# A change to a kernel

A Trainium2 kernel in raw Bass. Each change is traced through the code before it is run; then its result is given, and at the end why.

## The inputs

From the reference program:

~~~python
kernel_name = 'mk_adaln_d2_jaxref_r8_059e0f'
~~~

The reference program's inputs, by name, type and shape:

~~~text
L0_attn_x: float32 [1, 2048, 128]
L0_attn_norm_g: float32 [128]
L0_attn_norm_b: float32 [128]
L0_attn_qw: float32 [128, 128]
L0_attn_kw: float32 [128, 128]
L0_attn_vw: float32 [128, 128]
L0_attn_ow: float32 [128, 128]
L0_attn_ob: float32 [128]
L0_attn_ffn_norm_g: float32 [128]
L0_attn_ffn_norm_b: float32 [128]
L0_attn_w1: float32 [256, 128]
L0_attn_b1: float32 [256]
L0_attn_w2: float32 [128, 256]
L0_attn_b2: float32 [128]
L0_ffn_w_router: float32 [128, 8]
L0_ffn_w1: float32 [8, 128, 512]
L0_ffn_b1: float32 [8, 512]
L0_ffn_w2: float32 [8, 512, 128]
L0_ffn_b2: float32 [8, 128]
L0_c: float32 [1, 128]
L0_wmod: float32 [128, 768]
L1_attn_W_in: float32 [512, 128]
L1_attn_conv_w: float32 [256, 1, 4]
L1_attn_conv_b: float32 [256]
L1_attn_A_log: float32 [256, 16]
L1_attn_W_dt: float32 [256, 64]
L1_attn_b_dt: float32 [256]
L1_attn_W_B: float32 [16, 128]
L1_attn_W_C: float32 [16, 128]
L1_attn_W_out: float32 [128, 256]
L1_ffn_w_freq_real: float32 [128, 128]
L1_ffn_w_freq_imag: float32 [128, 128]
L1_ffn_bias: float32 [128]
L1_c: float32 [1, 128]
L1_wmod: float32 [128, 768]
~~~

## The kernel

This version passes the check below. Parts that the changes do not touch are left out, as marked.

~~~python
from contextlib import ExitStack
import numpy as np
import concourse.bass as bass
from concourse import mybir
ALU = mybir.AluOpType
# ... lines 6 to 11 stand in the diff
D = 128
TC = 512
NC = T // TC
NJ = TC // P
HEADS = 16
DH = D // HEADS
E = 8
HID = 512
NK = HID // P
NS = 16
DI = 256
ND = DI // P
TAPS = 4
# ... lines 25 to 30 stand in the diff
COL = {n: i for i, n in enumerate(COLS)}
def build(nc, a, out):
    ctx = ExitStack()
    with ctx:
        def sb(name, shape, dt=F32):
            return ctx.enter_context(nc.sbuf_tensor(name, shape, dt))
        def ps(name):
            return ctx.enter_context(nc.psum_tensor(name, [P, TC], F32))
        def sem(name):
            return ctx.enter_context(nc.semaphore(name))
        cols = sb("cols", [P, len(COLS)])
        ident = sb("ident", [P, P])
        tie = sb("tie", [P, E, E])
        sel = sb("sel", [96, 2 * NS], BF16)
        w_router = sb("w_router", [P, E])
        w_e1 = sb("w_e1", [P, E, HID])
        w_e2 = sb("w_e2", [P, E * NK, P])
        b_e1 = sb("b_e1", [P, E * NK])
        b_e2 = sb("b_e2", [P, NJ, P])
# ... lines 50 to 52 left out
        w_out = sb("w_out", [P, ND, P])
# ... lines 54 to 57 left out
        gates = sb("gates", [P, 4, P])
        mhalf = sb("mhalf", [P, NJ])
        X = sb("X", [P, NC * NJ, D])
# ... lines 61 to 64 left out
        ln_x = sb("ln_x", [P, NJ, D])
        wts = sb("wts", [P, 2, P])
        wT = sb("wT", [P, P])
        early = ExitStack()
        def sbe(name, shape, dt=F32):
            return early.enter_context(nc.sbuf_tensor(name, shape, dt))
        ones = sbe("ones", [P, 8])
        group_avg = sbe("group_avg", [P, P])
# ... lines 73 to 79 stand in the diff
        w_mod = sbe("w_mod", [P, 2, 6 * P])
        w_freq = sbe("w_freq", [P, 2, P])
        g_freq = sbe("g_freq", [P, 2, P])
        silu_c = sbe("silu_c", [P, 2])
        silu_cb = sbe("silu_cb", [P, 2, P])
        gate_t = sbe("gate_t", [P, 2, P])
        diag_ga = sbe("diag_ga", [P, P])
        hT = sbe("hT", [P, NC, TC])
        gn_st = sbe("gn_st", [P, NC, 6])
        gn_mv = sbe("gn_mv", [P, 2])
        gn_me = sbe("gn_me", [P, 2])
        gn_g = sbe("gn_g", [P, 2])
        gn_ve = sbe("gn_ve", [P, 1])
# ... lines 93 to 98 stand in the diff
        rnm = sbe("rnm", [P, 2 * NJ])
# ... lines 100 to 108 stand in the diff
        h3T = sb("h3T", [P, TC])
        h4T = h3T
        gel = sb("gel", [P, 2 * NK, TC])
        lg = sb("lg", [P, NJ, E])
        ex = sb("ex", [P, NJ, E])
        pr = sb("pr", [P, NJ, E])
        s4 = sb("s4", [P, 3, NJ])
        cmp_ = sb("cmp", [P, 2, NJ * E, E])
        rank = sb("rank", [P, NJ, E])
# ... lines 118 to 133 left out
        xc = sb("xc", [P, ND, TC])
        dt = sb("dt", [P, 2 * ND, TC])
        u = sb("u", [P, 2 * ND, TC])
        BCf = sb("BCf", [96, TC])
        P1 = sb("P1", [96, TC], BF16)
        ST = sb("ST", [96, 2, TC], BF16)
# ... lines 140 to 147 stand in the diff
        def half_of(t, c):
            return t[:, ND * (c % 2):ND * (c % 2) + ND, :]
        def col(n):
            return cols[:, COL[n]:COL[n] + 1]
        names = """ld_small ld_attn ld_ffn ld_moe ld_mam
# ... lines 153 to 159 stand in the diff
            mam_st0 mam_st mam_Bs mam_uo mam_Cs mam_zo mam_zs mam_bB mam_bC mam_ub mam_dA mam_sc mam_z mam_y mam_y2 mam_o mam_x
# ... lines 161 to 167 stand in the diff
                c, at = p // NP, 2 * (p % NP) + o
                head, tail, front = c + 2, c - 1, c + 1
                if 0 <= tail:
                    yield from {1: [("gate", tail)], 2: [("project", tail), ("ln_stats", tail)],
                                3: [("ln_apply", tail, 2)], 4: [("fft", tail)]}.get(at, [])
                if 0 < head < NC:
# ... lines 174 to 184 left out
            yield from [("total", NC * NP - 1), ("gate", NC - 1), ("project", NC - 1), ("ln_stats", NC - 1),
                        ("ln_apply", NC - 1, 2), ("fft", NC - 1)]
        @block.sync
        def _(sp):
            sp.dma_start(cols[:, :], a["cols"]).then_inc(s["ld_small"], 16)
            xv = a["x"].rearrange("(c j p) d -> c p j d", c=NC, j=NJ)
            for c in range(NC):
# ... lines 192 to 198 stand in the diff
            sp.dma_start(w_f2[:, :, :], a["w_f2"]).then_inc(s["ld_ffn"], 16)
            sp.dma_start(w_router[:, :], a["w_router"]).then_inc(s["ld_moe"], 16)
            sp.dma_start(w_e1[:, :, :], a["w_e1"]).then_inc(s["ld_moe"], 16)
            sp.dma_start(w_e2[:, :, :], a["w_e2"]).then_inc(s["ld_moe"], 16)
            sp.dma_start(b_e1[:, :], a["b_e1"]).then_inc(s["ld_moe"], 16)
            sp.dma_start(b_e2[:, :, :], a["b_e2"]).then_inc(s["ld_moe"], 16)
            for n, t in (("w_in", w_in), ("w_dt", w_dt), ("w_bc", w_bc), ("w_out", w_out), ("a_log", a_neg),
                         ("w_freq", w_freq), ("part_row", part_row), ("tie", tie), ("dft", dft)):
                sp.dma_start(t[:], a[n]).then_inc(s["ld_mam"], 16)
            ov = out.rearrange("(c j p) d -> c p j d", c=NC, j=NJ)
            for c in range(NC):
                sp.wait_ge(s["fft_x"], c + 1)
                sp.dma_start(ov[c], outb[:, c % 2, :, :]).then_inc(s[f"out_done{c % 2}"], 16)
            for p_ in range(2):
                sp.wait_ge(s[f"out_done{p_}"], 16 * (NC // 2))
        @block.gpsimd
        def _(pool):
            chain = [0]
            def link(ins):
                ins.then_inc(s["pool_chain"], 1)
                chain[0] += 1
                pool.wait_ge(s["pool_chain"], chain[0])
            L = [0]
            def ln():
                pool.wait_ge(s["ln_stats"], L[0] + 1)
                link(pool.tensor_scalar(ln_ve[:, :], ln_mv[:, :, 1], EPS, None, ALU.add))
# ... lines 225 to 229 left out
            def odd_input(p):
# ... lines 231 to 235 left out
                h = slice(2 * (p % 2), 2 * (p % 2) + 2)
                pool.tensor_tensor(UBo[:, h, :], half_of(u, c), Bsb[:, p % 2:p % 2 + 1, :].to_broadcast([P, ND, TC]),
                                   ALU.mult).then_inc(s["mam_uo"], 1)
            def odd_output(p):
# ... lines 240 to 243 left out
                pool.tensor_tensor(Zod[:, :, :], Hs[:, 2:4, :], Csb[:, p % 2:p % 2 + 1, :].to_broadcast([P, ND, TC]),
                                   ALU.mult).then_inc(s["mam_zo"], 1)
# ... lines 246 to 248 left out
                    pool.wait_ge(s["mam_y"], p - 1)
                h = slice(2 * (p % 2), 2 * (p % 2) + 2)
                pool.tensor_tensor(ZS[:, h, :], Zev[:, h, :], Zod[:, :, :], ALU.add).then_inc(s["mam_zs"], 1)
            link(pool.memset(mhalf[:, :], -0.5))
            pool.memset(ones[:, :], 1.0).then_inc(s["set_pool"], 1)
# ... lines 254 to 267 stand in the diff
                    ln()
                elif stage == "half" and k[0] == 1:
                    p = c
                    if 0 <= p + 1 < NC * NP and (p + 1) % NP:
                        odd_input(p + 1)
# ... lines 273 to 276 left out
                elif stage == "rows":
                    st = ST[:, c % 2, :]
                    pool.wait_ge(s["mam_st0"], c + 1)
                    link(pool.tensor_tensor(st[32:64, :], BCf[32:64, :], st[32:64, :], ALU.subtract))
                    link(pool.tensor_tensor(P1[64:96, :], BCf[64:96, :], st[64:96, :], ALU.subtract))
                    link(pool.tensor_tensor(BCf[64:96, :], BCf[64:96, :], st[64:96, :], ALU.subtract))
                    pool.tensor_tensor(st[64:96, :], BCf[64:96, :], P1[64:96, :], ALU.subtract).then_inc(s["mam_st"], 1)
                    pool.wait_ge(s["mam_st"], c + 1)
                elif stage == "fft":
# ... lines 286 to 288 left out
                    pool.tensor_tensor(XB[:, :, :], X[:, c * NJ:(c + 1) * NJ, :], bias_row[:, None, :].to_broadcast([P, NJ, D]),
                                       ALU.add).then_inc(s["fft_b"], 1)
        @block.vector
        def _(vec):
            chain = [0]
            L = [0]
            def link(ins):
                ins.then_inc(s["vec_chain"], 1)
                chain[0] += 1
                vec.wait_ge(s["vec_chain"], chain[0])
            def sig(ins, name, count):
                ins.then_inc(s[name], 1)
                vec.wait_ge(s[name], count)
            def ln_stats(c):
# ... lines 303 to 305 left out
                link(ins)
# ... lines 307 to 309 left out
            def ln_apply(c):
# ... lines 311 to 315 left out
                for j in range(NJ):
                    vec.tensor_scalar(ln_x[:, j, :], Xc[:, j, :], ln_mv[:, j, 0:1], ln_rs[:, j:j + 1],
                                      ALU.subtract, ALU.mult).then_inc(s["ln_xn"], 1)
                L[0] += 1
            def gn(g, gamma, beta):
                link(vec.bn_aggr(gn_mv[:, :], gn_st[:, :, :].rearrange("p c k -> p (c k)")))
                vec.tensor_copy(gn_me[:, 0:1], gn_mv[:, 0:1])
                vec.scalar_tensor_tensor(gn_me[:, 1:2], gn_mv[:, 0:1], gn_mv[:, 0:1], gn_mv[:, 1:2],
                                         ALU.mult, ALU.add).then_inc(s["gn_m"], 1)
                vec.wait_ge(s["gn_mm"], g + 1)
                link(vec.tensor_copy(gn_g[:, :], pO[:, 0:2]))
                link(vec.scalar_tensor_tensor(gn_ve[:, :], gn_g[:, 0:1], gn_g[:, 0:1], gn_g[:, 1:2],
                                              ALU.mult, ALU.subtract))
                vec.tensor_scalar(gn_ve[:, :], gn_ve[:, :], -1.0, EPS, ALU.mult, ALU.add).then_inc(s["gn_v"], 1)
                vec.wait_ge(s["gn_r"], g + 1)
                link(vec.tensor_tensor(gn_sb[:, 0:1], gn_rs[:, :], col(gamma), ALU.mult))
                link(vec.scalar_tensor_tensor(gn_sb[:, 1:2], gn_g[:, 0:1], gn_sb[:, 0:1], col(beta),
                                              ALU.mult, ALU.subtract))
                vec.tensor_scalar(gn_sb[:, 1:2], gn_sb[:, 1:2], -1.0, None, ALU.mult).then_inc(s["gn_ready"], 1)
            vec.wait_ge(s["silu_c_ready"], 1)
# ... lines 336 to 341 stand in the diff
                link(vec.tensor_copy(gates[:, 2 * l:2 * l + 2, :], pO[:, 0:256].rearrange("p (g d) -> p g d", g=2)))
                g = gates[:, 2 * l:2 * l + 2, :]
                link(vec.tensor_scalar(gate_t[:, :, :], g, 0.0, 2.0, ALU.is_ge, ALU.mult))
                link(vec.scalar_tensor_tensor(g, g, -1.0, g, ALU.mult, ALU.max))
                link(vec.tensor_scalar(g, g, 0.25, None, ALU.max))
                link(vec.scalar_tensor_tensor(g, gate_t[:, :, :], -1.0, g, ALU.add, ALU.mult))
                mc = mods[:, 4 * l:4 * l + 4].rearrange("p (a b) -> p a b", b=2)[:, :, 1]
                ins = vec.tensor_scalar(mc, mc, 1.0, None, ALU.add)
                if l == 0:
                    link(ins)
                    vec.wait_ge(s["ld_small"], 16 * NSM)
                    vec.tensor_tensor(diag_ga[:, :], ident[:, :], gates[:, 0, :], ALU.mult).then_inc(s["set_dve"], 1)
                else:
                    link(ins)
                    vec.tensor_tensor(bias_row[:, :], bias_row[:, :], gates[:, 3, :], ALU.mult).then_inc(s["set_dve"], 1)
            for c in range(NC):
                vec.wait_ge(ld_x[c], 16)
                ln_stats(c)
                ln_apply(c)
                if c:
                    vec.wait_ge(s["ln_evac"], c)
                    vec.bn_stats(gn_st[:, c - 1, :], hT[:, c - 1, :])
# ... lines 364 to 392 stand in the diff
                Xc = X[:, c * NJ:(c + 1) * NJ, :]
                sig(vec.tensor_tensor(Xc, Xc, j4([pB, pC][c % 2][:, :]), ALU.add), "ffn_x1", c + 1)
            for c in range(NC):
                vec.wait_ge(s["ffn_o"], c + 1)
                if c >= 2:
                    vec.wait_ge(s["ffn_tok"], c - 1)
                vec.scalar_tensor_tensor(x3T[:, c % 2, :], pY[c % 2][:, :], col("b2"), hT[:, c, :], ALU.add,
                                         ALU.add).then_inc(s["ffn_x3"], 1)
# ... lines 401 to 403 left out
            def route(c):
                vec.wait_ge(s["moe_rt"], c + 1)
                logits = pT[:, 0:NJ * E].rearrange("p (j e) -> p j e", j=NJ)
                mx, sm, rs = (s4[:, k, :] for k in range(3))
                def over(v):
                    return v[:, :, None].to_broadcast([P, NJ, E])
                link(vec.tensor_reduce(mx, logits, AX.X, ALU.max))
                vec.tensor_tensor(lg[:, :, :], logits, over(mx), ALU.subtract).then_inc(s["moe_lg"], 1)
                vec.wait_ge(s["moe_ex"], c + 1)
                link(vec.tensor_reduce(sm, ex[:, :, :], AX.X, ALU.add))
                link(vec.reciprocal(rs, sm))
                link(vec.tensor_tensor(pr[:, :, :], ex[:, :, :], over(rs), ALU.mult))
                flat = pr[:, :, :].rearrange("p j e -> p (j e)")
                mine = flat[:, :, None].to_broadcast([P, NJ * E, E])
                for j in range(NJ):
                    rows = slice(j * E, (j + 1) * E)
                    others = pr[:, j:j + 1, :].to_broadcast([P, E, E])
                    vec.tensor_tensor(cmp_[:, 0, rows, :], others, mine[:, rows, :], ALU.is_gt)
                    link(vec.tensor_tensor(cmp_[:, 1, rows, :], others, mine[:, rows, :], ALU.is_equal))
                    link(vec.tensor_tensor(cmp_[:, 1, rows, :], cmp_[:, 1, rows, :], tie[:, :, :], ALU.mult))
                link(vec.tensor_tensor(cmp_[:, 0, :, :], cmp_[:, 0, :, :], cmp_[:, 1, :, :], ALU.add))
                link(vec.tensor_reduce(rank[:, :, :].rearrange("p j e -> p (j e)"), cmp_[:, 0, :, :], AX.X, ALU.add))
                sig(vec.scalar_tensor_tensor(wts[:, c % 2, 0:NJ * E], rank[:, :, :].rearrange("p j e -> p (j e)"), 2.0, flat,
                                             ALU.is_lt, ALU.mult), "moe_w", c + 1)
            def weigh(c):
                vec.wait_ge(s["moe_bias"], c + 1)
                Xc = X[:, c * NJ:(c + 1) * NJ, :]
                sig(vec.tensor_tensor(Xc, Xc, j4(pT[:, :]), ALU.add), "moe_xb", c + 1)
            def moe_acc(g):
                c, e = divmod(g, E)
                vec.wait_ge(s["moe_g2"], NK * (g + 1))
                for j in range(NJ):
                    Xj = X[:, c * NJ + j, :]
                    ins = vec.scalar_tensor_tensor(Xj, pO[:, j * P:(j + 1) * P], wts[:, c % 2, j * E + e:j * E + e + 1], Xj,
                                                   ALU.mult, ALU.add)
                sig(ins, "moe_acc", g + 1)
            def conv(c):
                vec.wait_ge(s["mam_xr"], 2 * c + 2)
                for k in range(TAPS):
                    for d in range(ND):
# ... lines 444 to 446 left out
                        else:
                            ins = vec.scalar_tensor_tensor(cv[:, d, :], xr[:, d, k:k + TC], w, cv[:, d, :], ALU.mult, ALU.add)
# ... lines 449 to 494 left out
            def gate(c):
                vec.wait_ge(s["mam_y"], NS // 2 * (c + 1))
                for d in range(ND):
                    vec.tensor_tensor(y2[:, d, :], pY[d][:, :], half_of(gz, c)[:, d, :], ALU.mult).then_inc(s["mam_y2"], 1)
            def project(c):
                vec.wait_ge(s["mam_o"], c + 1)
                Xc = X[:, c * NJ:(c + 1) * NJ, :]
                sig(vec.tensor_tensor(Xc, Xc, j4(pT[:, :]), ALU.add), "mam_x", c + 1)
# ... lines 503 to 509 left out
            vec.tensor_copy(g_freq[:, 0, :], pH0[:, 0:P]).then_inc(s["fr_sb"], 1)
            vec.tensor_copy(g_freq[:, 1, :], pH1[:, 0:P]).then_inc(s["fr_sb"], 1)
            vec.wait_ge(s["exp_A"], 1)
            vec.tensor_scalar(a_neg[:, :, :], a_neg[:, :, :], -1.0, None, ALU.mult)
            vec.wait_ge(s["fft_mm"], 1)
            link(vec.scalar_tensor_tensor(w_fft[:, :], pH0[:, 0:P], 1.0 / D, gates[:, 3, :], ALU.mult, ALU.mult))
            vec.memset(xr[:, :, 0:TAPS - 1], 0.0).then_inc(s["mam_hist"], 1)
            for stage, c, *k in later_stages():
                if stage == "ln_stats":
                    ln_stats(c)
                elif stage == "ln_apply":
                    ln_apply(c)
                elif stage == "half":
                    half(c, *k)
                elif stage == "dt_part":
                    conv(c)
                elif stage in ("route", "weigh", "step", "gate", "project", "fft"):
                    {"route": route, "weigh": weigh, "step": step, "gate": gate, "project": project,
                     "fft": fft}[stage](c)
        @block.scalar
        def _(act):
            chain = [0]
            L = [0]
            def link(ins):
                ins.then_inc(s["act_chain"], 1)
                chain[0] += 1
                act.wait_ge(s["act_chain"], chain[0])
            act.dma_start(w_mod[:, 0, :], a["w_mod0"]).then_inc(s["ld_small"], 16)
            act.dma_start(group_avg[:, :], a["group_avg"]).then_inc(s["ld_small"], 16)
            act.dma_start(bias_row[:, :], a["fft_bias"].to_broadcast([P, P])).then_inc(s["ld_small"], 16)
            act.dma_start(w_mod[:, 1, :], a["w_mod1"]).then_inc(s["ld_small"], 16)
            act.wait_ge(s["ld_small"], 16 * NSM)
            nc.scalar.activation(silu_c[:, :], cols[:, COL["c0"]:COL["c0"] + 2], ACT.Silu).then_inc(s["silu_c_ready"], 1)
            def ln(dest, m):
                act.wait_ge(s["ln_tr"], L[0] + 1)
                nc.scalar.activation(dest, pT[:, :], ACT.Identity, bias=mods[:, m:m + 1],
                                     scale=mods[:, m + 1:m + 2]).then_inc(s["ln_evac"], 1)
                L[0] += 1
            act.wait_ge(s["set_dve"], 2)
            for c in range(NC):
                ln(hT[:, c, :], 0)
# ... lines 551 to 573 stand in the diff
                    xn_of(1, c + 1)
                for m in range(2):
                    act.wait_ge(s["ffn_h"], 2 * c + m + 1)
                    if c >= 2:
                        act.wait_ge(s["ffn_o"], c - 1)
                    nc.scalar.activation(h1[:, 2 * (c % 2) + m, :], pH[m][:, :], ACT.Silu,
                                         bias=col(f"b1_{m}")).then_inc(s["ffn_silu"], 1)
# ... lines 581 to 583 left out
            def turn(c):
                act.wait_ge(s["moe_wt"], c + 1)
                nc.scalar.copy(wT[:, :], pT[:, P:2 * P]).then_inc(s["moe_wts"], 1)
            def x_part(c):
                act.wait_ge(s["mam_hist"], c + 1)
                for d in range(ND):
                    act.wait_ge(s["mam_xz"], 4 * c + d + 1)
                    nc.scalar.copy(xr[:, d, TAPS - 1:TC + TAPS - 1], pH[d][:, :]).then_inc(s["mam_xr"], 1)
            def rows(c):
# ... lines 593 to 595 left out
                nc.scalar.copy(BCf[:, :], pT[0:96, :]).then_inc(s["mam_bcs"], 1)
                act.wait_ge(s["mam_bcs"], c + 1)
                nc.scalar.copy(ST[:, c % 2, :], BCf[:, :]).then_inc(s["mam_st0"], 1)
            def dt_part(c):
                v_ = half_of(dt, c)
                for d in range(ND):
                    act.wait_ge(s["mam_dtp"], 2 * c + d + 1)
                    nc.scalar.activation(v_[:, d, :], pH[d][:, :], ACT.Identity,
                                         bias=col(f"b_dt{d}")).then_inc(s["mam_v"], 1)
            def z_part(c):
                for d in range(ND):
                    act.wait_ge(s["mam_xz"], 4 * c + 3 + d)
                    nc.scalar.activation(half_of(gz, c)[:, d, :], pH[d][:, :], ACT.Silu).then_inc(s["mam_gz"], 1)
# ... lines 609 to 619 left out
            def hidden(g, ks):
                for k in ks:
# ... lines 622 to 624 left out
                    if n >= 2 * NK:
                        act.wait_ge(s["moe_g2"], n - 2 * NK + 1)
                    nc.scalar.activation(gel[:, n % (2 * NK), :], pH[n % 2][:, :], ACT.Gelu_apprx_tanh,
                                         bias=b_e1[:, NK * e + k:NK * e + k + 1]).then_inc(s["moe_g"], 1)
# ... lines 629 to 638 left out
            def odd_row(p):
# ... lines 640 to 642 left out
                nc.scalar.copy(Csb[:, p % 2, :], pC[:, :]).then_inc(s["mam_Cs"], 1)
            def odd_input_row(p):
# ... lines 645 to 647 left out
                nc.scalar.copy(Bsb[:, p % 2, :], pB[:, :]).then_inc(s["mam_Bs"], 1)
# ... lines 649 to 663 left out
            act.wait_ge(s["ld_mam"], 16 * NMA)
            nc.scalar.activation(a_neg[:, :, :], a_neg[:, :, :], ACT.Exp).then_inc(s["exp_A"], 1)
            for stage, c, *k in later_stages():
# ... lines 667 to 670 left out
                elif stage in ("route", "turn", "x_part", "rows", "dt_part", "z_part"):
                    {"route": route, "turn": turn, "x_part": x_part, "rows": rows, "dt_part": dt_part,
                     "z_part": z_part}[stage](c)
        @block.tensor
        def _(pe):
            mm = nc.tensor.matmul
# ... lines 677 to 679 left out
            def use(bank, free, count):
                if bank in held:
                    pe.wait_ge(s[held[bank][0]], held[bank][1])
                held[bank] = (free, count)
            def ln():
                use("pT", "ln_evac", L[0] + 1)
                pe.wait_ge(s["ln_xn"], NJ * (L[0] + 1))
                for j in range(NJ):
                    ins = nc.tensor.transpose(pT[:, j * P:(j + 1) * P], ln_x[:, j, :], ident[:, :])
                ins.then_inc(s["ln_tr"], 1)
                L[0] += 1
            def gn(g):
                pe.wait_ge(s["gn_m"], g + 1)
                mm(pO[:, 0:2], group_avg[:, :], gn_me[:, :], start=True, stop=True).then_inc(s["gn_mm"], 1)
            pe.wait_ge(s["ld_small"], 16 * NSM)
            pe.wait_ge(s["set_cb"], 2)
            for l in range(2):
                def wm(k):
                    return w_mod[:, l, k * P:(k + 1) * P]
                if l:
                    pe.wait_ge(s["set_dve"], 1)
                for i, k in enumerate((0, 1, 3, 4)):
                    mm(pT[:, i:i + 1], wm(k), silu_c[:, l:l + 1], start=True, stop=True)
                for i, k in enumerate((2, 5)):
                    ins = mm(pO[:, i * P:(i + 1) * P], silu_cb[:, l, :], wm(k), start=True, stop=True)
                    ins.then_inc(s["mod_mm"], 1)
            pe.wait_ge(s["set_dve"], 2)
            for c in range(NC):
                ln()
# ... lines 709 to 748 stand in the diff
                pe.wait_ge(s["ffn_x3"], c + 1)
                if c >= 2:
                    pe.wait_ge(s["ffn_x1"], c - 1)
                for j in range(NJ):
                    ins = mm([pB, pC][c % 2][:, j * P:(j + 1) * P], x3T[:, c % 2, j * P:(j + 1) * P], diag_ga[:, :],
                             start=True, stop=True)
                ins.then_inc(s["ffn_tok"], 1)
            for c in range(NC):
                pe.wait_ge(s["xn_ready"], NC + c + 1)
                for m in range(2):
                    if c:
                        pe.wait_ge(s["ffn_silu"], 2 * c + m - 1)
                    mm(pH[m][:, :], w_f1[:, m, :], xn[:, c % 2, :], start=True, stop=True).then_inc(s["ffn_h"], 1)
                if c:
                    ffn_tok(c - 1)
                for m in range(2):
# ... lines 765 to 767 left out
                    ins = mm(pY[c % 2][:, :], w_f2[:, m, :], h1[:, 2 * (c % 2) + m, :], start=(m == 0), stop=(m == 1))
                ins.then_inc(s["ffn_o"], 1)
            ffn_tok(NC - 1)
            pe.wait_ge(s["ld_mam"], 16 * NMA)
            pe.wait_ge(s["ffn_silu"], 2 * NC)
            for k in range(2):
                mm(pH[k][:, 0:P], w_freq[:, k, :], dft[:, 0, :], start=True, stop=False)
                mm(pH[k][:, 0:P], w_freq[:, 1 - k, :], dft[:, 1 + k, :], start=False, stop=True).then_inc(s["fr_mm"], 1)
            pe.wait_ge(s["fr_sb"], 2)
            mm(pH0[:, 0:P], g_freq[:, 0, :], dft[:, 0, :], start=True, stop=False)
            mm(pH0[:, 0:P], g_freq[:, 1, :], dft[:, 2, :], start=False, stop=True).then_inc(s["fft_mm"], 1)
# ... lines 779 to 785 stand in the diff
                for j in range(NJ):
                    ins = mm(pT[:, j * E:(j + 1) * E], h[:, j * P:(j + 1) * P], w_router[:, :], start=True, stop=True)
                ins.then_inc(s["moe_rt"], 1)
            def turn(c):
                use("pT", "moe_wts", c + 1)
                nc.tensor.transpose(pT[:, P:2 * P], wts[:, c % 2, :], ident[:, :]).then_inc(s["moe_wt"], 1)
            def weigh(c):
                use("pT", "moe_xb", c + 1)
                for j in range(NJ):
                    ins = mm(pT[:, j * P:(j + 1) * P], wT[:, :], b_e2[:, j, :], start=True, stop=True)
                ins.then_inc(s["moe_bias"], 1)
            def up(g, k):
                n = NK * g + k
                use(n % 2, "moe_g", n + 1)
                mm(pH[n % 2][:, :], w_e1[:, g % E, k * P:(k + 1) * P], h2T[:, g // E % 2, :],
                   start=True, stop=True).then_inc(s["moe_h"], 1)
            def down(g, k):
                n = NK * g + k
# ... lines 804 to 806 left out
                for j in range(NJ):
                    ins = mm(pO[:, j * P:(j + 1) * P], gel[:, n % (2 * NK), j * P:(j + 1) * P], w_e2[:, NK * (g % E) + k, :],
                             start=(k == 0 and j == 0), stop=(k == NK - 1 and j == NJ - 1), skip_group_check=True)
                ins.then_inc(s["moe_g2"], 1)
            def half(p, o):
                g = p + AHEAD
                if g < NC * E:
# ... lines 814 to 819 left out
                if 0 < g <= NC * E:
# ... lines 821 to 827 left out
            def x_part(c):
                pe.wait_ge(s["ln_evac"], L3[0])
                for d in range(ND):
                    use(d, "mam_xr", 2 * c + d + 1)
                    mm(pH[d][:, :], w_in[:, d, :], h3T[:, :], start=True, stop=True).then_inc(s["mam_xz"], 1)
            def rows(c):
                use("pT", "mam_bcs", c + 1)
                mm(pT[0:96, :], w_bc[:, :], h3T[:, :], start=True, stop=True).then_inc(s["mam_bc"], 1)
            def dt_part(c):
                for d in range(ND):
                    use(d, "mam_v", 2 * c + d + 1)
                    mm(pH[d][:, :], w_dt[:, d, :], h3T[:, :], start=True, stop=True).then_inc(s["mam_dtp"], 1)
            def z_part(c):
                for d in range(ND):
                    use(d, "mam_gz", 2 * c + d + 1)
                    mm(pH[d][:, :], w_in[:, ND + d, :], h3T[:, :], start=True, stop=True).then_inc(s["mam_xz"], 1)
            def row_b(p, o):
# ... lines 845 to 852 left out
                mm(pB[:, :], sel[:, 2 * k + o:2 * k + o + 1].to_broadcast([96, P]), ST[:, c % 2, :], start=True, stop=True).then_inc(s["mam_bB"], 1)
            def row_c(m):
# ... lines 855 to 859 left out
                mm(pC[:, :], sel[:, NS + n:NS + n + 1].to_broadcast([96, P]), ST[:, c % 2, :], start=True, stop=True).then_inc(s["mam_bC"], 1)
# ... lines 861 to 868 left out
            def project(c):
                pe.wait_ge(s["mam_y2"], 2 * c + 2)
                use("pT", "mam_x", c + 1)
                for j in range(NJ):
                    for d in range(ND):
                        ins = mm(pT[:, j * P:(j + 1) * P], y2[:, d, j * P:(j + 1) * P], w_out[:, d, :],
                                 start=(d == 0), stop=(d == 1))
                ins.then_inc(s["mam_o"], 1)
            def fft(c):
                use("pT", "fft_x", c + 1)
                for j in range(NJ):
                    ins = mm(pT[:, j * P:(j + 1) * P], h4T[:, j * P:(j + 1) * P], w_fft[:, :], start=True, stop=True)
                ins.then_inc(s["fft_o"], 1)
            for stage, c, *k in later_stages():
                if stage == "ln_apply":
# ... lines 884 to 886 left out
                elif stage == "half":
                    half(c, *k)
                elif stage in ("route", "turn", "weigh", "x_part", "rows", "dt_part", "z_part", "total", "project", "fft"):
                    {"route": route, "turn": turn, "weigh": weigh, "x_part": x_part, "rows": rows, "dt_part": dt_part,
                     "z_part": z_part, "total": total, "project": project, "fft": fft}[stage](c)
def constants():
    n = np.arange(D)
    turn = 2 * np.pi * (np.outer(n, n) % D) / D
    dft = np.stack([np.cos(turn), np.sin(turn), -np.sin(turn)], 1).astype(np.float32)
    group = (n[:, None] // DH == n[None, :] // DH).astype(np.float32) / DH
    tie = np.broadcast_to((np.arange(E)[None, :] < np.arange(E)[:, None]).astype(np.float32), (P, E, E))
    m = np.arange(96) % 32
    part_row = (m[:, None] == np.arange(2 * NS)[None, :]).astype(np.float32)
    gam = np.float32(1.0) - np.exp(np.linspace(np.log(1 / 32), np.log(1 / 512), HEADS).astype(np.float32))
    return {"dft": dft, "group_avg": group, "tie": np.ascontiguousarray(tie), "part_row": part_row,
            "ident": np.eye(P, dtype=np.float32), "gamma": np.repeat(gam.astype(np.float32), DH)}
def kernel(**inputs):
    import concourse.bacc as bacc
    from concourse.bass_utils import run_bass_kernel_spmd
    v = {k: np.asarray(x) for k, x in inputs.items()}
    k = constants()
    def tiles(w, n):
        return w.reshape(w.shape[0], n, -1)
# ... lines 910 to 916 stand in the diff
        "b1_0": v["L0_attn_b1"][:P], "b1_1": v["L0_attn_b1"][P:], "b2": v["L0_attn_b2"],
        "conv_b0": v["L1_attn_conv_b"][:P], "conv_b1": v["L1_attn_conv_b"][P:],
        "b_dt0": v["L1_attn_b_dt"][:P], "b_dt1": v["L1_attn_b_dt"][P:],
        "c0": v["L0_c"][0], "c1": v["L1_c"][0], "gamma": k["gamma"],
    }
# ... lines 922 to 924 left out
    w_dt = np.zeros((P, DI), np.float32)
    w_dt[:RANK] = v["L1_attn_W_dt"].T
    b_e2 = np.zeros((P, NJ, P), np.float32)
    for j in range(NJ):
        b_e2[j * E:(j + 1) * E, j] = v["L0_ffn_b2"]
    bc = np.concatenate([v["L1_attn_W_B"], v["L1_attn_W_C"]], 0).T
# ... lines 931 to 937 stand in the diff
        "b_e1": v["L0_ffn_b1"].reshape(E * NK, P).T, "b_e2": b_e2,
        "w_mod0": v["L0_wmod"], "w_mod1": v["L1_wmod"],
        "w_in": tiles(v["L1_attn_W_in"].T, 4), "w_dt": tiles(w_dt, ND),
        "w_bc": np.concatenate([bc, bc, bc], 1), "w_out": rows(v["L1_attn_W_out"].T, ND),
        "a_log": rows(v["L1_attn_A_log"], ND),
        "w_freq": np.stack([v["L1_ffn_w_freq_real"], v["L1_ffn_w_freq_imag"]], 1),
        "fft_bias": v["L1_ffn_bias"][None],
    }
    arrays = {n: np.ascontiguousarray(x) for n, x in arrays.items()}
# ... lines 947 to 949 left out
    out = nc.dram_tensor("out_0", (T, D), F32, kind="ExternalOutput").ap()
    build(nc, aps, out)
    r = run_bass_kernel_spmd(nc, [{f"in_{n}": x for n, x in arrays.items()}], core_ids=[0])
    return r.results[0]["out_0"].reshape(1, T, D)
~~~

## The check

Each version is built for the chip and then run in the instruction-level simulator with its race detector on. The run must end, and the outputs must be finite and agree with the reference within bounds. A version can fail by a data race, a semaphore race, a deadlock, NaN or inf, wrong values, a read of memory that it has not written, or a refusal by the build. The simulator fills memory that was never written with NaN and refuses most reads of bytes that still belong to an earlier tile.

## Change 1, to the kernel above

~~~diff
--- before.py
+++ after.py
@@ -6,6 +6,7 @@
 ACT = mybir.ActivationFunctionType
 AX = mybir.AxisListType
 F32 = mybir.dt.float32
+F32R = mybir.dt.float32r
 BF16 = mybir.dt.bfloat16
 P = 128
 T = 2048
@@ -25,6 +26,7 @@
 RANK = 64
 EPS = 1e-5
 NP = NS // 2
+NR = DH // 2
 AHEAD = 12
 COLS = ["norm_g", "norm_b", "ob", "ffn_g", "ffn_b", "b1_0", "b1_1", "b2", "conv_b0", "conv_b1",
         "b_dt0", "b_dt1", "c0", "c1", "gamma"] + [f"conv_w{d}{k}" for d in range(ND) for k in range(TAPS)]
@@ -73,7 +75,7 @@
         dft = sbe("dft", [P, 3, P])
         part_row = sbe("part_row", [96, 2 * NS])
         w_qkv = sbe("w_qkv", [P, 3, P])
-        w_kq_rep = sbe("w_kq_rep", [P, 2, DH, P])
+        pick = sbe("pick", [P, DH, P], F32R)
         w_o = sbe("w_o", [P, P])
         w_f1 = sbe("w_f1", [P, 2, P])
         w_f2 = sbe("w_f2", [P, 2, P])
@@ -93,6 +95,8 @@
         gn_rs = sbe("gn_rs", [P, 1])
         gn_sb = sbe("gn_sb", [P, 2])
         xn = sbe("xn", [P, 2, TC])
+        qk_hi = sbe("qk_hi", [P, 4, TC], F32R)
+        qk_lo = sbe("qk_lo", [P, 4, TC], F32R)
         vp = sbe("vp", [P, TC])
         att_t = sbe("att_t", [P, TC])
         nrm = sbe("nrm", [P, 2 * NJ])
@@ -100,9 +104,12 @@
         x3T = sbe("x3T", [P, 2, TC])
         S = sbe("S", [P, DH, TC])
         q2 = sbe("q2", [P, 2, TC])
-        rb = sbe("rb", [P, 2, TC])
+        rb = sbe("rb", [P, 4, TC])
         U = sbe("U", [P, 2, TC])
-        ZA = sbe("ZA", [P, 2, TC])
+        Qsb = sbe("Qsb", [P, 2, TC])
+        ZAe = sbe("ZAe", [P, 2, TC])
+        ZAo = sbe("ZAo", [P, TC])
+        ZAs = sbe("ZAs", [P, 2, TC])
         h1 = sbe("h1", [P, 4, TC])
         early.close()
         h2T = sb("h2T", [P, 2, TC])
@@ -140,8 +147,10 @@
         HL = sb("HL", [P, ND, NS])
         outb = sb("outb", [P, 2, NJ, D])
         XB = sb("XB", [P, NJ, D])
-        pT, pO, pH0, pH1, pY0, pY1, pB, pC = (ps(n) for n in ("pT", "pO", "pH0", "pH1", "pY0", "pY1", "pB", "pC"))
-        pH = [pH0, pH1]
+        pT, pO, pY0, pY1, pB, pC = (ps(n) for n in ("pT", "pO", "pY0", "pY1", "pB", "pC"))
+        pH01 = ctx.enter_context(nc.psum_tensor("pH01", [P, 2, TC], F32))
+        pH = [pH01[:, 0, :], pH01[:, 1, :]]
+        pH0, pH1 = pH
         pY = [pY0, pY1]
         def j4(ap):
             return ap.rearrange("p (j d) -> p j d", j=NJ)
@@ -153,7 +162,8 @@
             silu_c_ready mod_mm set_cb set_dve set_pool fr_mm fr_sb fft_mm exp_A
             ln_stats ln_rstd ln_xn ln_tr ln_evac
             gn_m gn_mm gn_v gn_r gn_ready xn_ready
-            att_qkv att_sq att_ss att_nr att_r att_rb att_rbs att_kb att_qb att_u att_z att_ow att_x2
+            att_pick att_qkv att_sq att_hi att_lo att_ss att_nr att_r att_rb att_rbs att_vp
+            att_kb att_qb att_qs att_u att_sc att_z att_zo att_zs att_ow att_x2
             ffn_h ffn_silu ffn_o ffn_x3 ffn_tok ffn_x1
             moe_rt moe_lg moe_ex moe_w moe_wt moe_wts moe_bias moe_xb moe_h moe_g moe_g2 moe_acc
             mam_hist mam_xz mam_xr mam_gz mam_dtp mam_bc mam_bcs mam_cv mam_xc mam_v mam_ab mam_ex mam_w mam_ln mam_dt mam_u
@@ -161,7 +171,7 @@
             fft_o fft_b fft_x vec_chain act_chain pool_chain out_done0 out_done1""".split()
         s = {n: sem(n) for n in names}
         ld_x = [sem(f"ld_x{c}") for c in range(NC)]
-        NSM, NAT, NFF, NMO, NMA = 6, 3, 2, 5, 9
+        NSM, NAT, NFF, NMO, NMA = 6, 2, 2, 5, 9
         block = ctx.enter_context(nc.Block())
         def later_stages():
             def between(p, o):
@@ -192,7 +202,6 @@
                 sp.dma_start(X[:, c * NJ:(c + 1) * NJ, :], xv[c]).then_inc(ld_x[c], 16)
                 if c == 0:
                     sp.dma_start(ident[:, :], a["ident"]).then_inc(s["ld_small"], 16)
-            sp.dma_start(w_kq_rep[:, :, :, :], a["w_kq_rep"]).then_inc(s["ld_attn"], 16)
             sp.dma_start(w_qkv[:, :, :], a["w_qkv"]).then_inc(s["ld_attn"], 16)
             sp.dma_start(w_o[:, :], a["w_o"]).then_inc(s["ld_attn"], 16)
             sp.dma_start(w_f1[:, :, :], a["w_f1"]).then_inc(s["ld_ffn"], 16)
@@ -254,14 +263,33 @@
             for c in range(NC):
                 ln()
             gn(0)
-            pool.wait_ge(s["ld_moe"], 16 * NMO)
-            pool.wait_ge(s["set_dve"], 1)
-            gb = gates[:, 1:2, :]
-            pool.tensor_tensor(w_e2[:, :, :], w_e2[:, :, :], gb.to_broadcast([P, E * NK, P]), ALU.mult).then_inc(s["set_pool"], 1)
-            pool.tensor_tensor(b_e2[:, :, :], b_e2[:, :, :], gb.to_broadcast([P, NJ, P]), ALU.mult).then_inc(s["set_pool"], 1)
             pool.wait_ge(s["ld_mam"], 16 * NMA)
-            pool.tensor_tensor(w_out[:, :, :], w_out[:, :, :], gates[:, 2:3, :].to_broadcast([P, ND, P]), ALU.mult).then_inc(s["set_pool"], 1)
             pool.tensor_copy(sel[:, :], part_row[:, :]).then_inc(s["set_pool"], 1)
+            for c in range(NC):
+                for r in range(NR):
+                    R = NR * c + r
+                    pool.wait_ge(s["att_qs"], R + 1)
+                    pool.wait_ge(s["att_sc"], R + 1)
+                    if R:
+                        pool.wait_ge(s["att_zs"], R)
+                    pool.tensor_tensor(ZAo[:, :], Qsb[:, R % 2, :], S[:, 2 * r + 1, :], ALU.mult).then_inc(s["att_zo"], 1)
+                    pool.wait_ge(s["att_zo"], R + 1)
+                    pool.wait_ge(s["att_z"], R + 1)
+                    if R >= 2:
+                        pool.wait_ge(s["att_ow"], R - 1)
+                    pool.tensor_tensor(ZAs[:, R % 2, :], ZAe[:, R % 2, :], ZAo[:, :], ALU.add).then_inc(s["att_zs"], 1)
+                if c == 0:
+                    pool.wait_ge(s["ld_moe"], 16 * NMO)
+                part = slice(E * NK // NC * c, E * NK // NC * (c + 1))
+                gb = gates[:, 1:2, :]
+                pool.tensor_tensor(w_e2[:, part, :], w_e2[:, part, :], gb.to_broadcast([P, E * NK // NC, P]),
+                                   ALU.mult).then_inc(s["set_pool"], 1)
+                if c == 0:
+                    pool.tensor_tensor(b_e2[:, :, :], b_e2[:, :, :], gb.to_broadcast([P, NJ, P]),
+                                       ALU.mult).then_inc(s["set_pool"], 1)
+                if c == 1:
+                    pool.tensor_tensor(w_out[:, :, :], w_out[:, :, :], gates[:, 2:3, :].to_broadcast([P, ND, P]),
+                                       ALU.mult).then_inc(s["set_pool"], 1)
             gn(1)
             for stage, c, *k in later_stages():
                 if stage == "ln_stats":
@@ -336,6 +364,9 @@
             vec.tensor_copy(silu_cb[:, 0, :], silu_c[:, 0:1].to_broadcast([P, P])).then_inc(s["set_cb"], 1)
             vec.tensor_copy(silu_cb[:, 1, :], silu_c[:, 1:2].to_broadcast([P, P])).then_inc(s["set_cb"], 1)
             vec.memset(wts[:, :, :], 0.0)
+            vec.tensor_copy(pick[:, :, :].rearrange("p i (h v) -> p i h v", v=DH),
+                            ident[:, :].rearrange("p (h i) -> p i h", i=DH)[:, :, :, None].to_broadcast([P, DH, HEADS, DH])
+                            ).then_inc(s["att_pick"], 1)
             for l in range(2):
                 vec.wait_ge(s["mod_mm"], 2 * l + 2)
                 vec.tensor_copy(mods[:, 4 * l:4 * l + 4], pT[:, 0:4])
@@ -364,29 +395,53 @@
             vec.wait_ge(s["ln_evac"], NC)
             link(vec.bn_stats(gn_st[:, NC - 1, :], hT[:, NC - 1, :]))
             gn(0, "norm_g", "norm_b")
-            for c in range(NC):
+            def qk_parts(c):
+                for k in range(2):
+                    vec.wait_ge(s["att_hi"], 2 * c + k + 1)
+                    vec.tensor_tensor(qk_lo[:, 2 * (c % 2) + k, :], pY[k][:, :], qk_hi[:, 2 * (c % 2) + k, :].bitcast(F32),
+                                      ALU.subtract).then_inc(s["att_lo"], 1)
+            def norms(c):
                 vec.wait_ge(s["att_nr"], c + 1)
                 link(vec.tensor_scalar(nrm[:, :], nrm[:, :], 1e-12, None, ALU.max))
-                link(vec.reciprocal(rnm[:, :], nrm[:, :]))
-                vec.tensor_scalar(rnm[:, 0:NJ], rnm[:, 0:NJ], float(1.0 / np.sqrt(DH)), None, ALU.mult).then_inc(s["att_r"], 1)
+                vec.reciprocal(rnm[:, :], nrm[:, :]).then_inc(s["att_r"], 1)
+            def values(c):
                 vec.wait_ge(s["att_qkv"], 3 * c + 3)
                 vec.wait_ge(s["att_rbs"], 2 * c + 2)
-                link(vec.tensor_tensor(vp[:, :], pB[:, :], rb[:, 1, :], ALU.mult))
-                for i in range(DH):
-                    n = DH * c + i
-                    vec.wait_ge(s["att_kb"], n + 1)
-                    sig(vec.tensor_tensor(U[:, i % 2, :], pH[i % 2][:, :], vp[:, :], ALU.mult), "att_u", n + 1)
-                    link(vec.tensor_tensor_scan(S[:, i, :], col("gamma").to_broadcast([P, TC]), U[:, i % 2, :],
-                                                S[:, i, TC - 1:TC] if c else 0.0, ALU.mult, ALU.add))
-                    vec.wait_ge(s["att_qb"], n + 1)
-                    if n >= 2:
-                        vec.wait_ge(s["att_ow"], n - 1)
-                    vec.tensor_tensor(ZA[:, i % 2, :], [pC, pT][i % 2][:, :], S[:, i, :], ALU.mult).then_inc(s["att_z"], 1)
-                vec.wait_ge(s["att_ow"], DH * (c + 1))
-                link(vec.tensor_tensor(att_t[:, :], pO[:, :], rb[:, 0, :], ALU.mult))
+                sig(vec.tensor_tensor(vp[:, :], pB[:, :], rb[:, 2 * (c % 2) + 1, :], ALU.mult), "att_vp", c + 1)
+            def finish(c):
+                vec.wait_ge(s["att_ow"], NR * (c + 1))
+                link(vec.scalar_tensor_tensor(att_t[:, :], pO[:, :], float(1.0 / np.sqrt(DH)), rb[:, 2 * (c % 2), :],
+                                              ALU.mult, ALU.mult))
                 sig(vec.scalar_tensor_tensor(hT[:, c, :], att_t[:, :], col("ob"), hT[:, c, :], ALU.add, ALU.add),
                     "att_x2", c + 1)
                 link(vec.bn_stats(gn_st[:, c, :], hT[:, c, :]))
+            qk_parts(0)
+            norms(0)
+            values(0)
+            for c in range(NC):
+                for r in range(NR):
+                    R = NR * c + r
+                    vec.wait_ge(s["att_kb"], R + 1)
+                    sig(vec.tensor_tensor(U[:, :, :], pH01[:, :, :], vp[:, None, :].to_broadcast([P, 2, TC]), ALU.mult),
+                        "att_u", R + 1)
+                    if c:
+                        vec.wait_ge(s["att_zo"], R - NR + 1)
+                    for o in range(2):
+                        i = 2 * r + o
+                        ins = vec.tensor_tensor_scan(S[:, i, :], col("gamma").to_broadcast([P, TC]), U[:, o, :],
+                                                     S[:, i, TC - 1:TC] if c else 0.0, ALU.mult, ALU.add)
+                    sig(ins, "att_sc", R + 1)
+                    if r == 0 and c:
+                        finish(c - 1)
+                    vec.wait_ge(s["att_qb"], 2 * R + 1)
+                    if R >= 2:
+                        vec.wait_ge(s["att_zs"], R - 1)
+                    vec.tensor_tensor(ZAe[:, R % 2, :], pC[:, :], S[:, 2 * r, :], ALU.mult).then_inc(s["att_z"], 1)
+                    if c + 1 < NC and r < NR - 1:
+                        [qk_parts, norms, lambda c: None][r](c + 1)
+                if c + 1 < NC:
+                    values(c + 1)
+            finish(NC - 1)
             gn(1, "ffn_g", "ffn_b")
             def ffn_x1(c):
                 vec.wait_ge(s["ffn_tok"], c + 1)
@@ -551,23 +606,41 @@
             def xn_of(k, c):
                 act.wait_ge(s["gn_ready"], k + 1)
                 if c >= 2:
-                    act.wait_ge(s["att_kb" if k == 0 else "ffn_h"], (DH if k == 0 else 2) * (c - 1))
-                    if k == 0:
-                        act.wait_ge(s["att_qb"], DH * (c - 1))
+                    act.wait_ge(s["att_qkv" if k == 0 else "ffn_h"], (3 if k == 0 else 2) * (c - 1))
                 nc.scalar.activation(xn[:, c % 2, :], hT[:, c, :], ACT.Identity, bias=gn_sb[:, 1:2],
                                      scale=gn_sb[:, 0:1]).then_inc(s["xn_ready"], 1)
-            xn_of(0, 0)
-            for c in range(NC):
-                if c + 1 < NC:
-                    xn_of(0, c + 1)
+            def qk_parts(c):
                 for k in range(2):
                     act.wait_ge(s["att_qkv"], 3 * c + k + 1)
+                    if c >= 2:
+                        act.wait_ge(s["att_qb"], 2 * NR * (c - 1))
+                    nc.scalar.copy(qk_hi[:, 2 * (c % 2) + k, :], pY[k][:, :]).then_inc(s["att_hi"], 1)
                     nc.scalar.activation(q2[:, k, :], pY[k][:, :], ACT.Square).then_inc(s["att_sq"], 1)
+            def norms(c):
                 act.wait_ge(s["att_ss"], c + 1)
-                nc.scalar.activation(nrm[:, :], pC[:, 0:2 * NJ], ACT.Sqrt).then_inc(s["att_nr"], 1)
-                act.wait_ge(s["att_rb"], c + 1)
+                nc.scalar.activation(nrm[:, :], pY1[:, 0:2 * NJ], ACT.Sqrt).then_inc(s["att_nr"], 1)
+            def spread(c):
                 for k in range(2):
-                    nc.scalar.copy(rb[:, k, :], pY[k][:, :]).then_inc(s["att_rbs"], 1)
+                    act.wait_ge(s["att_rb"], 2 * c + k + 1)
+                    if c >= 2:
+                        act.wait_ge(s["att_x2"], c - 1)
+                    nc.scalar.copy(rb[:, 2 * (c % 2) + k, :], pY[k][:, :]).then_inc(s["att_rbs"], 1)
+            xn_of(0, 0)
+            qk_parts(0)
+            xn_of(0, 1)
+            norms(0)
+            spread(0)
+            for c in range(NC):
+                for r in range(NR):
+                    R = NR * c + r
+                    act.wait_ge(s["att_qb"], 2 * R + 2)
+                    if R >= 2:
+                        act.wait_ge(s["att_zo"], R - 1)
+                    nc.scalar.copy(Qsb[:, R % 2, :], pT[:, :]).then_inc(s["att_qs"], 1)
+                    if c + 1 < NC and r < NR - 1:
+                        [qk_parts, norms, spread][r](c + 1)
+                if c + 2 < NC:
+                    xn_of(0, c + 2)
             xn_of(1, 0)
             for c in range(NC):
                 if c + 1 < NC:
@@ -709,40 +782,60 @@
             gn(0)
             pe.wait_ge(s["ld_attn"], 16 * NAT)
             pe.wait_ge(s["set_pool"], 1)
-            for c in range(NC):
-                x_ = xn[:, c % 2, :]
+            pe.wait_ge(s["att_pick"], 1)
+            def qkv(c):
                 pe.wait_ge(s["xn_ready"], c + 1)
                 if c:
-                    pe.wait_ge(s["att_x2"], c)
+                    pe.wait_ge(s["att_rbs"], 2 * c)
+                    pe.wait_ge(s["att_vp"], c)
                 for k, bank in enumerate((pY0, pY1, pB)):
-                    mm(bank[:, :], w_qkv[:, k, :], x_, start=True, stop=True).then_inc(s["att_qkv"], 1)
+                    mm(bank[:, :], w_qkv[:, k, :], xn[:, c % 2, :], start=True, stop=True).then_inc(s["att_qkv"], 1)
+            def norms(c):
                 pe.wait_ge(s["att_sq"], 2 * c + 2)
+                pe.wait_ge(s["att_lo"], 2 * c + 2)
                 for k in range(2):
                     for j in range(NJ):
-                        ins = mm(pC[:, k * NJ + j:k * NJ + j + 1], q2[:, k, j * P:(j + 1) * P], ones[:, 0:1],
+                        ins = mm(pY1[:, k * NJ + j:k * NJ + j + 1], q2[:, k, j * P:(j + 1) * P], ones[:, 0:1],
                                  start=True, stop=True)
                 ins.then_inc(s["att_ss"], 1)
+            def spread(c):
                 pe.wait_ge(s["att_r"], c + 1)
                 for k in range(2):
                     for j in range(NJ):
                         r = rnm[:, k * NJ + j:k * NJ + j + 1].to_broadcast([P, P])
                         ins = mm(pY[k][:, j * P:(j + 1) * P], r, ident[:, :], start=True, stop=True)
-                ins.then_inc(s["att_rb"], 1)
-                def project(i):
-                    n = DH * c + i
-                    pe.wait_ge(s["att_z"], n)
-                    mm(pO[:, :], w_o[:, :], ZA[:, (i - 1) % 2, :], start=(i == 1), stop=(i == DH)).then_inc(s["att_ow"], 1)
-                for i in range(DH):
-                    n = DH * c + i
-                    if n >= 2:
-                        pe.wait_ge(s["att_u"], n - 1)
-                    mm(pH[i % 2][:, :], w_kq_rep[:, 0, i, :], x_, start=True, stop=True).then_inc(s["att_kb"], 1)
-                    if n >= 2:
-                        pe.wait_ge(s["att_z"], n - 1)
-                    mm([pC, pT][i % 2][:, :], w_kq_rep[:, 1, i, :], x_, start=True, stop=True).then_inc(s["att_qb"], 1)
-                    if i:
-                        project(i)
-                project(DH)
+                    ins.then_inc(s["att_rb"], 1)
+            def replicate(bank, c, k, i):
+                mm(bank, pick[:, i, :], qk_hi[:, 2 * (c % 2) + k, :], start=True, stop=False)
+                return mm(bank, pick[:, i, :], qk_lo[:, 2 * (c % 2) + k, :], start=False, stop=True)
+            def out_part(R):
+                c, r = divmod(R, NR)
+                if r == 0 and c:
+                    pe.wait_ge(s["att_x2"], c)
+                pe.wait_ge(s["att_zs"], R + 1)
+                mm(pO[:, :], w_o[:, :], ZAs[:, R % 2, :], start=(r == 0), stop=(r == NR - 1)).then_inc(s["att_ow"], 1)
+            for stage in (qkv, norms, spread):
+                stage(0)
+            for c in range(NC):
+                for r in range(NR):
+                    R = NR * c + r
+                    if r == 0:
+                        pe.wait_ge(s["att_lo"], 2 * c + 2)
+                    if R:
+                        pe.wait_ge(s["att_u"], R)
+                    replicate(pH0, c, 1, 2 * r)
+                    replicate(pH1, c, 1, 2 * r + 1).then_inc(s["att_kb"], 1)
+                    if R:
+                        pe.wait_ge(s["att_z"], R)
+                    replicate(pC[:, :], c, 0, 2 * r).then_inc(s["att_qb"], 1)
+                    if R:
+                        pe.wait_ge(s["att_qs"], R)
+                    replicate(pT[:, :], c, 0, 2 * r + 1).then_inc(s["att_qb"], 1)
+                    if R:
+                        out_part(R - 1)
+                    if c + 1 < NC and r < NR - 1:
+                        [qkv, norms, spread][r](c + 1)
+            out_part(NR * NC - 1)
             gn(1)
             pe.wait_ge(s["ld_ffn"], 16 * NFF)
             def ffn_tok(c):
@@ -779,7 +872,7 @@
             def route(c):
                 pe.wait_ge(s["ln_evac"], L[0])
                 if c == 0:
-                    pe.wait_ge(s["set_pool"], 5)
+                    pe.wait_ge(s["set_pool"], 4 + NC)
                     pe.wait_ge(s["ld_moe"], 16 * NMO)
                 h = h2T[:, c % 2, :]
                 use("pT", "moe_w", c + 1)
@@ -910,7 +1003,6 @@
     def rows(w, n):
         return w.reshape(n, P, -1).transpose(1, 0, 2)
     qT, kT, vT = (v[f"L0_attn_{n}w"].T for n in "qkv")
-    rep = [np.repeat(w.reshape(D, HEADS, DH).transpose(0, 2, 1), DH, axis=2) for w in (kT, qT)]
     cols = {
         "norm_g": v["L0_attn_norm_g"], "norm_b": v["L0_attn_norm_b"], "ob": v["L0_attn_ob"],
         "ffn_g": v["L0_attn_ffn_norm_g"], "ffn_b": v["L0_attn_ffn_norm_b"],
@@ -931,7 +1023,7 @@
     arrays = {
         "x": v["L0_attn_x"][0], "cols": np.stack([cols[n] for n in COLS], 1), "ident": k["ident"],
         "group_avg": k["group_avg"], "dft": k["dft"], "tie": k["tie"], "part_row": k["part_row"],
-        "w_qkv": np.stack([qT, kT, vT], 1), "w_kq_rep": np.stack(rep, 1), "w_o": v["L0_attn_ow"].T,
+        "w_qkv": np.stack([qT, kT, vT], 1), "w_o": v["L0_attn_ow"].T,
         "w_f1": tiles(v["L0_attn_w1"].T, 2), "w_f2": rows(v["L0_attn_w2"].T, 2),
         "w_router": v["L0_ffn_w_router"], "w_e1": v["L0_ffn_w1"].transpose(1, 0, 2),
         "w_e2": v["L0_ffn_w2"].reshape(E * NK, P, D).transpose(1, 0, 2),
~~~

### Trace

1. Hunks in the diff's order.
- Constants: `F32R`, `NR = DH // 2` = 4.
- Early SBUF: `w_kq_rep` becomes `pick`; `qk_hi`, `qk_lo` are added; `rb` grows to 4 slots; `ZA` becomes `Qsb, ZAe, ZAo, ZAs`.
- PSUM: `pH01` of two banks replaces `pH0, pH1`, which become views.
- Semaphores: the att list is widened; `NAT` goes from 3 to 2, and one load goes.
- Pool: the odd-row multiply and sum; `w_e2` scaled in four parts.
- Vector: `pick` is built; `qk_parts, norms, values, finish` and a loop by pairs.
- Scalar: split, norms, spread, `Qsb` copies.
- PE: qkv, norms, spread, replicate, out_part; route waits `4 + NC`.
- Host: `rep` is removed.

2. Space. Early bytes added per partition: `pick` 4096, `qk_hi` and `qk_lo` 16384, `rb` 4096, `Qsb` 4096, `ZAe` 4096, `ZAo` 2048, `ZAs` 4096. Removed: `w_kq_rep` 8192 and `ZA` 4096. Net growth is 26624. The listed early tensors come to about 114 KB, and the printed permanent ones to a few tens of KB (`w_e1` and `w_e2` 16384 each, `X` 8192). Some allocations are left out, but the sum stays well under about 208 KiB. PSUM is 6 + 2 = 8 banks.

3. Does `pick` reproduce `rep`? `pick[p, i, h*8+v] = ident[p, h*8+i]`, so the product gives row `h*8+i` at output `h*8+v`. The old `rep` held column `h*8+i` at the same place. The values agree. `ident` is loaded under `ld_small`; vector waits `silu_c_ready`, which scalar raises after `16 * NSM`. PE waits `att_pick`. The matmul operands are both F32R, and each is written as F32R by a compute engine. `qk_lo` subtracts the rounded `qk_hi` through a F32 view, so hi + lo keeps the precision. Correct.

4. `pH01` read: `U` takes two banks in one vector instruction, with one PSUM input and one SBUF input. The Trainium skill states that reading multiple banks in one instruction is allowed on TRN2, and only a second PSUM tensor input is bad. Later `pH[m][:, :]` and `pH0[:, 0:P]` slice a view of the same width.

5. PE loop. R=0: `att_lo >= 2`, write pH0, pH1, `att_kb` 1; pC, `att_qb` 1; pT, `att_qb` 2. R=1: `att_u >= 1`, `att_z >= 1`, `att_qs >= 1` guard the three rewrites, then `out_part(0)`. R=15: 15 for each, then `out_part(15)` after the loop. Each guard is the reader of that bank for R-1. The earlier use of pT was evacuated by scalar before `xn_ready`, on which `qkv(0)` waits.

6. Pool pair. R=5: waits `att_qs` 6, `att_sc` 6, `att_zs` 5 before writing `ZAo`; waits its own `att_zo` 6, then `att_z` 6, and `att_ow >= 4`, which is `out_part(3)`, the last reader of `ZAs[1]`. Scalar rewrites `Qsb[1]` at R=5 after `att_zo >= 4`, the read for R=3. Vector rewrites `ZAe[1]` after `att_zs >= 4`, also R=3. All slots close. Self waits also meet the skill's warning about GpSimd order.

7. Scans. At c=1, r=0, R=4: `att_zo >= 1`, so pool has read the old `S[:, 1]`. `sig(ins, "att_sc", R + 1)` sits on the second scan; the first has no wait of its own, but precedes it on vector's strict FIFO. The skill warns about tails only for a next instruction without a wait; here the read of `S[:, 2r]` comes after the later scan's completion is awaited. `U` was awaited through `att_u`. Closed.

8. Could the chunk overlap deadlock? At R=4 PE writes the replicas from counts of R=3, then `out_part(3)` needs `att_zs` 4. Vector has finished `ZAe` of R=3, so pool can supply it. Vector's `finish(0)` waits `att_ow >= 4`, which that matmul raises. `out_part(4)` at R=5 waits `att_x2 >= 1`, from `finish(0)`. Then `qkv(2)` at R=4 needs `xn_ready` 3: scalar ran `xn_of(0, 2)` at the end of c=0, waiting `att_qkv >= 3`, already met. It also needs `att_rbs >= 4` and `att_vp >= 2`, both met in c=0. Norms at r=1 appear on PE, scalar and vector, and spread at r=2 on PE and scalar, after the needed producers. At c=3 nothing is prefetched. No cycle.

9. Reuse of the split buffers. Scalar's `qk_parts(2)` waits `att_qb >= 8`, all of chunk 0's replicas. Vector's `qk_lo` follows `att_hi` and inherits it. `rb` for c=2 waits `att_x2 >= 1`, `finish(0)`; this is raised at R=4, while spread(2) runs at R=6. `nrm`, `rnm` and `q2` close through `att_r`, `att_nr` and `att_ss`.

10. pY1 as norm scratch: PE waits `att_sq` and `att_lo` at 2c+2, so both readers of pY1 are finished. Spread waits `att_r`, after scalar's Sqrt. `qkv(c+1)` waits both `att_rbs` counts.

11. Two readers of one bank? Scalar issues copy (`att_hi`), then Square on `pY[k]`, while vector after `att_hi` subtracts from the same `pY[k]`. Nothing orders Square against the subtract. The PSUM page says that reads against reads of one bank and quadrant collide on silicon. This is a true hazard of the chip. As a memory race, two reads conflict in no bytes; whether the check's bank rule counts two reads is not stated. It stays open.

12. Counts. `set_pool`: ones 1, sel 1, `w_e2` 4, `b_e2` 1, `w_out` 1 = 8 = `4 + NC`. Slices are 8 of 32. The dropped `set_dve` wait is covered: `att_qs` comes from scalar after `set_dve` 2, so gates 1 and 2 are written. `ld_attn` has two loads, `NAT` 2.

13. Scale: `1/sqrt(DH)` moved from `rnm` to `finish`; used once. Even plus odd products through `w_o` in four accumulations equal the old eight. `gn(1)` writes pO after `gn_m` 2, which follows `finish(3)`.

14. Aliasing: later tensors take early addresses, yet vector writes `xr` only after `fft_mm`, and `gn_ready` 2 follows all attention work, so the moved early buffers are dead.

15. The forecast is a pass. The riskiest new access is the unordered pair of reads of `pY[k]` in step 11; no write meets them, since PE waits `att_sq` and `att_lo`. If that pair is counted as a bank conflict, the failure would be a data race.

Verdict before the run: it passes the check (chance of passing: 73 in 100).

### Result

The version failed with a data race.

~~~text
PsumBankConflict: PSUM bank conflict (core 0): DVE READ(pY0) and the earlier Activation READ(pY0) both use PSUM bank 2, partitions 0-31, and nothing orders them: the earlier instruction is Activation instruction #12 and engine DVE is only synchronized with Activation instructions through #11.
Prior Instruction I-2421 : ACT Activation out=[dt.float32@q2_set:[[1024, 128], [1, 512]]] in=[dt.float32@pY0_set:[[512, 128], [1, 512]], 0, 1, 0] func=ActivationFunctionType.Square  update:S[att_sq]++1
Current Instruction I-850 : DVE TensorTensor wait:S[att_hi]>=1 out=[dt.float32r@qk_lo_set:[[2048, 128], [1, 512]]] in=[dt.float32@pY0_set:[[512, 128], [1, 512]], dt.float32@qk_hi_set:[[2048, 128], [1, 512]]] op=AluOpType.subtract  update:S[att_lo]++1
~~~

## Trying a fix

Step 11 found it: the Square into q2 (Activation #12, raising att_sq) and the DVE subtract into qk_lo both read pY0, bank 2; att_hi >= 1 covers Activation only through #11. The subtract must also await that Square, for both k.

~~~diff
--- before.py
+++ after.py
@@ -399,4 +399,5 @@
                 for k in range(2):
                     vec.wait_ge(s["att_hi"], 2 * c + k + 1)
+                    vec.wait_ge(s["att_sq"], 2 * c + k + 1)
                     vec.tensor_tensor(qk_lo[:, 2 * (c % 2) + k, :], pY[k][:, :], qk_hi[:, 2 * (c % 2) + k, :].bitcast(F32),
                                       ALU.subtract).then_inc(s["att_lo"], 1)
~~~

Square number 2c+k+1 is the last scalar read of pY[k] before the norms, so the added wait separates both readers for every chunk. Scalar reaches it needing only att_qkv and, later, att_qb of an older chunk, so no cycle forms. Later att_sq increments follow the counted ones on the same engine. No space or count changes. The other printed bank handovers look closed; a second hidden fault, in values or in left-out code, is the remaining risk. Chance of passing: 87 in 100.

The patched version passed the check.

The pass confirms that awaiting Square k, besides the copy, orders the two readers of `pY[k]`, and that the check finds no second fault; the patched version was not run on a chip. The patch cures the fault. It gives up only the overlap of Square k with subtract k, and keeps the split by `qk_hi` and `qk_lo`. Raising `att_hi` from the Square instead of the copy would be another place; no run tested that. The try's list of what scalar needs is short: from chunk 1 on, the Squares also stand behind scalar's `Qsb` copy of the same pair and its wait on `att_qb`, and from chunk 2 on behind its wait on `att_zo` too. None of these waits needs the subtract of the same chunk as the Squares, only those of earlier chunks, so there is still no cycle.

## Why change 1 failed

The PSUM page of the Trainium skill gives the deciding rule: two engines may not access one bank and quadrant at the same time, reads against reads included. Before the change scalar alone read `pY0` and `pY1` in the attention, so no second reader could meet its Square.

A chip would be harmed too, where the two reads overlap: the same page gives `PSUM_COLLISION`, status 1004 and mostly wrong data for colliding reads. Not run on a chip.

The trace in hindsight. Step 11 reached the exact pair: "Nothing orders Square against the subtract." It then set the hazard aside with "two reads conflict in no bytes; whether the check's bank rule counts two reads is not stated", and left the matter open. The rule goes by bank and quadrant, not by bytes, and the page that the step cites includes reads against reads. With an unordered pair already in hand, a failure was the better forecast.

Step 15 repeats the error: "no write meets them, since PE waits `att_sq` and `att_lo`" protects the bank from PE's next write and does not separate the two readers.

Steps 9 and 10 checked the reuse of the buffers and of pY1 by later writers, and those waits hold. The net growth in step 2 recounts to 26624 bytes. The patched version passed with no other change, so the check found no second fault behind this one.

To carry over. When a change gives a PSUM bank a second reading engine, check that each access by one engine is ordered, either way round, against each access by the other to the same quadrant. A wait on a semaphore covers the other engine only up to the instruction that raised it, not a later read of the bank. Two unordered reads of one bank and quadrant by two engines are a fault even though no bytes are written.
